# A change to a kernel

A Trainium2 kernel in Tile for eight cores. Each change is traced through the code before it is run; then its result is given, and at the end why.

## The inputs

From the reference program:

~~~python
kernel_name = 'mk_conv_seq_d1_conv_nchw16_fcec8b'
_drawn_inputs = setup_float32
def setup_float32(seed: int = 0):
    np.random.seed(seed)
    _w = jnp.asarray
    def _rec_inputs():
        import jax
        import jax.numpy as jnp
        _gk = jax.random.key(0)
        x = -0.003879 + 1.002 * jax.random.normal(jax.random.fold_in(_gk, 1), (1, 16, 88, 88), jnp.float32)
        return x
    x = _rec_inputs()
    def _L0_conv_setup():
        import jax, jax.numpy as jnp
        import numpy as np
        NMEM, NSEQ, C, WF, HF = (30, 16, 256, 22, 22)
        WL, HL = (88, 88)
        ALPHA = 20.0
        def _bilinear(x, size):
            return jax.image.resize(x, x.shape[:-2] + tuple(size), method='bilinear', antialias=False)
        key = jax.random.key(0)
        k1, k2, k3, k4 = jax.random.split(key, 4)
        return {'test_scores': jax.random.normal(k1, (1, NSEQ, WL, HL), jnp.float32), 'train_labels': jax.random.uniform(k2, (NMEM, NSEQ, WL, HL), jnp.float32), 'test_feat': jax.random.normal(k3, (1, NSEQ, C, WF, HF), jnp.float32), 'train_feats': jax.random.normal(k4, (NMEM, NSEQ, C, WF, HF), jnp.float32), 'softmax_temp': jnp.full((1,), 50.0, jnp.float32)}
    _L0_conv_all = _L0_conv_setup()
    _L0_conv_in = {k: v for k, v in _L0_conv_all.items() if k in ('train_labels', 'test_feat', 'train_feats', 'softmax_temp', )}
    del _L0_conv_all
    return {
        "x": x,
        "L0_conv_train_labels": _L0_conv_in["train_labels"],
        "L0_conv_test_feat": _L0_conv_in["test_feat"],
        "L0_conv_train_feats": _L0_conv_in["train_feats"],
        "L0_conv_softmax_temp": _L0_conv_in["softmax_temp"],
    }
def setup_float32(seed=0):
    import zlib
    import numpy as np
    out = dict(_drawn_inputs(seed))
    spreads = {}
    factors = {'L0_conv_train_labels': 6.938, 'L0_conv_test_feat': 6.713, 'L0_conv_train_feats': 6.945}
    for name, (base, spread) in spreads.items():
        noise = np.random.default_rng([zlib.crc32(name.encode()), seed]).standard_normal(out[name].shape)
        drawn = base * np.exp(spread * noise) if base else spread * noise
        out[name] = jnp.asarray(drawn.astype(out[name].dtype))
    for name, factor in factors.items():
        out[name] = (out[name] * factor).astype(out[name].dtype)
    return out
def setup_inputs():
    return {k: jnp.asarray(v).astype(jnp.bfloat16) for k, v in setup_float32(0).items()}
~~~

## The kernel

This version passes the check below.

~~~python
import ml_dtypes
import numpy as np
import concourse.tile as tile
from concourse import bass, mybir
BF = mybir.dt.bfloat16
F32 = mybir.dt.float32
ACT = mybir.ActivationFunctionType
ALU = mybir.AluOpType
AX = mybir.AxisListType
ET = mybir.EngineType
NM, NS, P2 = 30, 2, 484
NJ = NM * P2
NCH = 114
MAS = (30, 26)
MB = NM - MAS[1]
LATE = 10
IB = (0, 110, 228, 356)
E20 = float(np.exp(-20.0))
BATCHES = ((1,) * 14 + (4, 4, 4, 4), (4, 4, 4, 4, 4, 4, 4, 2))
GROUPS = (0, 3, 7, 11, 15, 22, 30, 38, 46, 54, 62, 70, 78, 86, 94, 102, 110, 114)
KW0 = 20
T_SAFE_BITS = 0x4270
ALL = ("core_a", "core_b", "hbm")
def input_shard_spec():
    return {
        "x": (None, ALL, None, None),
        "L0_conv_train_labels": (None, ALL, None, None),
        "L0_conv_test_feat": (None, ALL, None, None, None),
        "L0_conv_train_feats": (None, ALL, None, None, None),
    }
def _up_weights():
    u = np.zeros((22, 88), np.float32)
    for Y in range(88):
        src = (Y + 0.5) / 4 - 0.5
        y0 = int(np.floor(src))
        f = src - y0
        u[min(max(y0, 0), 21), Y] += 1 - f
        u[min(max(y0 + 1, 0), 21), Y] += f
    return u
def _row_plan():
    u = _up_weights()
    pairs, mats = [], []
    for x in range(22):
        rows = {}
        for y in range(22):
            i = x * 22 + y
            b = next((b for b in range(4) if IB[b] <= x * 22 and x * 22 + 22 <= IB[b] + 128), None)
            if b is None:
                b = next(b for b in range(4) if IB[b] <= i < IB[b] + 128)
            rows.setdefault(b, []).append((i - IB[b], y))
        out = []
        for b, lst in rows.items():
            m = np.zeros((128, 128), np.float32)
            for r, y in lst:
                m[r, :88] = u[y]
            out.append((b, len(mats)))
            mats.append(m)
        pairs.append(out)
    return pairs, np.stack(mats, 1)
def kernel(tc: tile.TileContext, ins: dict, outs: list) -> None:
    nc = tc.nc
    x_in = ins["x"]
    lab_in = ins["L0_conv_train_labels"]
    te_in = ins["L0_conv_test_feat"]
    tr_in = ins["L0_conv_train_feats"]
    temp_in = ins["L0_conv_softmax_temp"]
    out = outs[0]
    pairs, mats = _row_plan()
    n_mat = mats.shape[1]
    m_of = [(128 * k) // P2 for k in range(NCH)]
    m_end = [min(128 * k + 127, NJ - 1) // P2 for k in range(NCH)]
    def plan(ma):
        win = -(-ma // 2)
        k1 = max(k for k in range(NCH) if m_of[k] < ma)
        k_split = next(k for k in range(NCH) if m_of[k] < win <= m_end[k])
        n_slot = k1 + 2
        mk = np.zeros((128, n_slot, 32), np.float32)
        items = []
        for k in range(k1 + 1):
            m = (128 * k + np.arange(128)) // P2
            for mm in range(m_of[k], min(m_end[k] + 1, ma)):
                hit = (m == mm).astype(np.float32)
                slot = k if mm // win == m_of[k] // win else n_slot - 1
                c = 2 * (mm % win)
                mk[:, slot, c], mk[:, slot, c + 1] = 0.25 * hit, hit
            items.append((k, k, m_of[k] // win))
            if k == k_split:
                items.append((k, n_slot - 1, 1))
        groups = []
        for w in range(2):
            its = [it for it in items if it[2] == w]
            n = 4 * round(len(its) / 12)
            groups += [its[:n], its[n:2 * n], its[2 * n:]]
        return dict(ma=ma, win=win, k1=k1, k_split=k_split, n_slot=n_slot, mk=mk, groups=groups)
    pl = [plan(ma) for ma in MAS]
    kb = pl[1]["k1"]
    mk_b = np.zeros((128, NCH - kb, 4), np.float32)
    for k in range(kb, NCH):
        m = (128 * k + np.arange(128)) // P2
        for mm in range(max(m_of[k], MAS[1]), m_end[k] + 1):
            hit = (m == mm).astype(np.float32)
            c = 2 * (mm - m_of[k])
            mk_b[:, k - kb, c], mk_b[:, k - kb, c + 1] = 0.25 * hit, hit
    sel = np.zeros((128, 30), np.float32)
    for g in range(4):
        sel[32 * g:32 * g + 30] = np.eye(30)
    w0 = np.array([0.875, 0.625, 0.375, 0.125], np.float32)
    w1 = w0[::-1]
    wx = np.broadcast_to(np.stack([w0, w1])[None, :, None, :], (128, 2, 23, 4))
    wq = np.broadcast_to(np.stack([w0 * w0, 2 * w0 * w1, w1 * w1], 1)[None] / 29, (128, 4, 3))
    def const(name, a, dt=ml_dtypes.bfloat16):
        return nc.inline_tensor(np.ascontiguousarray(a.astype(dt)), name=name)
    u_d = const("c_up", mats)
    mka_d = [const(f"c_mask_a{s}", pl[s]["mk"]) for s in range(NS)]
    mkb_d = const("c_mask_b", mk_b)
    sel_d = const("c_sel", sel)
    id_d = const("c_ident", np.eye(128, dtype=np.float32))
    wx_d = const("c_wx", wx, np.float32)
    wq_d = const("c_wq", wq, np.float32)
    with (
        tc.sbuf_pool(name="cst", bufs=1) as cst,
        tc.sbuf_pool(name="feat", bufs=1) as feat,
        tc.sbuf_pool(name="sqp", bufs=1) as sqp,
        tc.sbuf_pool(name="ep", bufs=26) as ep,
        tc.sbuf_pool(name="sm", bufs=1) as sm,
        tc.tile_pool(name="dr", bufs=1, space=bass.MemoryType.DRAM) as drp,
        tc.psum_pool(name="ps", bufs=4) as psp,
        tc.psum_pool(name="acc", bufs=2) as accp,
        tc.psum_pool(name="nrm", bufs=1) as nrmp,
    ):
        te = cst.tile([128, NS, 2, P2], BF, name="te")
        tr = [feat.tile([128, 2, 128 * NCH], BF, name=f"tr{s}") for s in range(NS)]
        tcol = cst.tile([128, 1], BF, name="tcol")
        ones = cst.tile([128, 128], BF, name="ones")
        lab = [None, None]
        lt = [cst.tile([NCH, 128], BF, name=f"lt{s}") for s in range(NS)]
        zpad = cst.tile([1, NCH * 128 - NJ], BF, name="zpad")
        lsc = drp.tile([NS, NCH * 128], BF, name="lsc")
        wa = [None, None]
        wb = cst.tile([128, NCH - kb, 4], BF, name="wb")
        selt = cst.tile([128, 30], BF, name="selt")
        lb = [cst.tile([128, NCH], BF, name=f"lb{s}") for s in range(NS)]
        pfb = [cst.tile([128, 4, NM], F32, name=f"pfb{s}") for s in range(NS)]
        safe = cst.tile([128, 1], F32, name="safe")
        ident = cst.tile([128, 128], BF, name="ident")
        ut = cst.tile([128, n_mat, 128], BF, name="ut")
        wxt = cst.tile([128, 2, 23, 4], F32, name="wxt")
        wqt = cst.tile([128, 4, 3], F32, name="wqt")
        one = cst.tile([128, 1], F32, name="one")
        S = cst.tile([128, 25], F32, name="S")
        xs = cst.tile([88, NS, 88], BF, name="xs")
        rn = [cst.tile([128, NCH], F32, name=f"rn{s}") for s in range(NS)]
        te_src = te_in.rearrange("o s (h c) x y -> c (o s) h (x y)", h=2)
        starts = []
        for s in range(NS):
            m = 0
            starts.append([])
            for n in BATCHES[s]:
                starts[s].append((m, n))
                m += n
        def load(s, g, engs=None):
            m, n = starts[s][g]
            for h in range(2):
                (engs[h] if engs else nc.sync).dma_start(
                    out=tr[s][:, h, m * P2:(m + n) * P2].rearrange("c (m j) -> c m j", m=n),
                    in_=tr_in[m:m + n, s, h * 128:(h + 1) * 128].rearrange("m c x y -> c m (x y)"),
                )
        def load_lab(s, eng):
            lab[s] = cst.tile([60, 11, 2, 88], BF, name="lab")
            for yh in range(2):
                eng.dma_start(
                    out=lab[s][yh::2].rearrange("p y r x -> p y (r x)"),
                    in_=lab_in[:, s, 44 * yh:44 * yh + 44].rearrange("m (y q) x -> m y (q x)", q=4)[:, :, 88:264],
                )
        def lab_down(s):
            t1 = sm.tile([60, 22, 22], BF, name="t1")
            lv = lab[s].rearrange("p y r (x q) -> p (y r) x q", q=4)
            nc.gpsimd.tensor_tensor(out=t1[:], in0=lv[:, :, :, 1], in1=lv[:, :, :, 2], op=ALU.add)
            ld = sm.tile([60, 11, 22], BF, name="ld")
            tv = t1.rearrange("p (y r) x -> p y r x", r=2)
            nc.gpsimd.tensor_tensor(out=ld[:], in0=tv[:, :, 0], in1=tv[:, :, 1], op=ALU.add)
            lds[s] = ld
        lds = [None, None]
        def lab_out(s):
            nc.sync.dma_start(
                out=lsc[s, 0:NJ].rearrange("(p j) -> p j", p=60), in_=lds[s].rearrange("p y x -> p (y x)")
            )
        def lab_back(s):
            nc.sync.dma_start(out=lt[s][:], in_=lsc[s].rearrange("(k j) -> k j", j=128))
        nbank = nrmp.tile([128, 512], F32, name="nbank")
        H = P2 // 2
        ts = [cst.tile([128, 2, P2], BF, name=f"ts{s}") for s in range(NS)]
        tn_st = [None, None]
        def te_squares(s):
            te2 = sqp.tile([128, 2, P2], BF, name="te2", bufs=1)
            for h in range(2):
                nc.vector.tensor_mul(te2[:, h], te[:, s, h], te[:, s, h])
            tl = sqp.tile([128, P2], F32, name="tl", bufs=1)
            rt = sqp.tile([128, P2], F32, name="rt", bufs=1)
            tn_st[s] = (te2, [None, None], tl, rt)
        def te_sums(s, a):
            te2 = tn_st[s][0]
            tn = psp.tile([128, 512], F32, name="ps")
            for h in range(2):
                nc.tensor.matmul(
                    tn[:, :H], lhsT=ones[:], rhs=te2[:, h, a * H:a * H + H], start=h == 0, stop=h == 1
                )
            tn_st[s][1][a] = tn
        def te_ln(s, a):
            nc.scalar.activation(tn_st[s][2][:, a * H:a * H + H], tn_st[s][1][a][:, :H], ACT.Ln)
        def te_exp(s, a):
            c = slice(a * H, a * H + H)
            nc.scalar.activation(tn_st[s][3][:, c], tn_st[s][2][:, c], ACT.Exp, scale=-0.5)
        def te_norm(s):
            te2 = tn_st[s][0]
            tn = [psp.tile([128, 512], F32, name="ps") for a in range(2)]
            for h in range(2):
                for a in range(2):
                    nc.tensor.matmul(
                        tn[a][:, :H], lhsT=ones[:], rhs=te2[:, h, a * H:a * H + H], start=h == 0, stop=h == 1
                    )
            tn_st[s][1][:] = tn
            for a in range(2):
                te_ln(s, a)
            for a in range(2):
                te_exp(s, a)
        def te_scale(s):
            rt = tn_st[s][3]
            for h, y in ((0, slice(0, 11)), (0, slice(11, 22)), (1, slice(0, 22))):
                nc.vector.scalar_tensor_tensor(
                    out=ts[s][:, h].rearrange("p (x y) -> p x y", x=22)[:, :, y],
                    in0=te[:, s, h].rearrange("p (y x) -> p x y", y=22)[:, :, y],
                    scalar=tcol[:, 0:1],
                    in1=rt.rearrange("p (y x) -> p x y", y=22)[:, :, y],
                    op0=ALU.mult,
                    op1=ALU.mult,
                )
        def labels(s):
            lp = accp.tile([128, NCH], BF, name="lp", tag="accw", bufs=1)
            nc.tensor.transpose(lp[:], lt[s][:], ident[:NCH, :NCH])
            nc.vector.tensor_scalar_mul(lb[s][:], lp[:], safe[:, 0:1])
        def weigh(s, a, b):
            wn = wa[s].rearrange("p k (m t) -> p k m t", t=2)[:, a:b, :, 0]
            nc.vector.tensor_mul(wn, wn, lb[s][:, a:b].unsqueeze(2).to_broadcast([128, b - a, 16]))
        def weigh_rest(s):
            sl, ks = pl[s]["n_slot"] - 1, pl[s]["k_split"]
            wn = wa[s].rearrange("p k (m t) -> p k m t", t=2)[:, sl, :, 0]
            nc.vector.tensor_mul(wn, wn, lb[s][:, ks:ks + 1].to_broadcast([128, 16]))
            if s == 1:
                wn = wb.rearrange("p k (a b) -> p k a b", b=2)[:, :, :, 0]
                nc.vector.tensor_mul(wn, wn, lb[s][:, kb:].unsqueeze(2).to_broadcast([128, NCH - kb, 2]))
        nss = {}
        def norm_squares(s, g):
            c0, c1 = GROUPS[g], GROUPS[g + 1]
            a, b = c0 * 128, c1 * 128
            wd = b - a
            sq = sqp.tile([128, 2, 1024], BF, name="sq")
            ss = sqp.tile([128, 1024], BF, name="ss", bufs=4)
            for h in range(2):
                nc.vector.tensor_mul(sq[:, h, :wd], tr[s][:, h, a:b], tr[s][:, h, a:b])
            nc.vector.tensor_add(ss[:, :wd], sq[:, 0, :wd], sq[:, 1, :wd])
            nss[s, g] = ss
        def norm_sums(s, g):
            ss = nss.pop((s, g))
            c0, c1 = GROUPS[g], GROUPS[g + 1]
            n = c1 - c0
            npt = nbank[:, 128 * s + c0:128 * s + c1]
            for i in range(n):
                nc.tensor.matmul(
                    npt[:, i:i + 1], lhsT=ss[:, i * 128:(i + 1) * 128], rhs=ones[:, 0:1],
                    start=True, stop=True,
                )
            ln = sm.tile([128, 8], F32, name="ln", bufs=2)
            nc.scalar.activation(ln[:, :n], npt[:, :n], ACT.Ln)
            nss[s, g] = ln
        def norm_exp(s, g):
            c0, c1 = GROUPS[g], GROUPS[g + 1]
            ln = nss.pop((s, g))
            nc.scalar.activation(rn[s][:, c0:c1], ln[:, :c1 - c0], ACT.Exp, scale=-0.5)
        def true_max_softmax():
            f = tr[1].rearrange("p h j -> p (h j)")
            pos = 0
            def take(n, dt):
                nonlocal pos
                size = n * (2 if dt is F32 else 1)
                v = f[:, pos:pos + size]
                pos += size + size % 2
                return v.bitcast(F32) if dt is F32 else v
            onesf = take(128, F32)
            ten = take(2 * P2, BF).rearrange("p (h i) -> p h i", h=2)
            tex = take(2 * P2, BF).rearrange("p (h i) -> p h i", h=2)
            trm = take(2 * P2, BF).rearrange("p (h i) -> p h i", h=2)
            sqf = take(2 * P2, F32).rearrange("p (h i) -> p h i", h=2)
            rrep = take(P2, F32)
            lrow = take(22 * 2 * 88, BF).rearrange("p (y r x q) -> p (y r) x q", r=2, x=22, q=4)
            lcol = take(44 * 22, F32).rearrange("p (y r x) -> p y r x", r=2, x=22)
            lrep = take(P2, F32)
            lg = take(P2, F32)
            el = take(P2, F32)
            rtp = take(4, F32)
            small = take(4, F32)
            nc.vector.memset(onesf, 1.0)
            tf = take(2, F32)
            nc.vector.tensor_copy(tf[:, 0:1], tcol[:])
            with tc.For_i(0, NM, 1) as m:
                for s in range(NS):
                    nc.gpsimd.dma_start(out=ten, in_=te_src[:, s])
                    nc.gpsimd.dma_start(
                        out=trm,
                        in_=tr_in[bass.ds(m, 1), s].rearrange("m (h c) x y -> c (m h) (x y)", h=2),
                    )
                    for r in range(2):
                        nc.gpsimd.dma_start(
                            out=lrow.rearrange("p (y r) x q -> p y r (x q)", r=2)[:, :, r],
                            in_=lab_in[bass.ds(m, 1), s]
                            .rearrange("m (y q) x -> m y q x", q=4)[:, :, 1 + r]
                            .to_broadcast([128, 22, 88]),
                        )
                    nc.vector.tensor_copy(
                        tex.rearrange("p h (x y) -> p h x y", x=22),
                        ten.rearrange("p h (y x) -> p h x y", y=22),
                    )
                    nc.vector.tensor_mul(sqf, tex, tex)
                    rp = psp.tile([128, 512], F32, name="ps")
                    for b in range(4):
                        for h in range(2):
                            nc.tensor.matmul(
                                rp[:, b:b + 1], lhsT=sqf[:, h, IB[b]:IB[b] + 128], rhs=onesf[:, 0:1],
                                start=h == 0, stop=h == 1,
                            )
                    nc.scalar.activation(rtp, rp[:, 0:4], ACT.Ln)
                    nc.scalar.activation(rtp, rtp, ACT.Exp, scale=-0.5)
                    nc.vector.tensor_scalar_mul(rtp, rtp, tf[:, 0:1])
                    nc.vector.tensor_mul(sqf, trm, trm)
                    pn = psp.tile([128, 512], F32, name="ps")
                    for h in range(2):
                        nc.tensor.matmul(pn[:, :P2], lhsT=onesf, rhs=sqf[:, h], start=h == 0, stop=h == 1)
                    nc.scalar.activation(rrep, pn[:, :P2], ACT.Ln)
                    nc.scalar.activation(rrep, rrep, ACT.Exp, scale=-0.5)
                    nc.vector.tensor_add(
                        lcol.rearrange("p y r x -> p (y r) x"), lrow[:, :, :, 1], lrow[:, :, :, 2]
                    )
                    nc.vector.tensor_add(
                        lrep.rearrange("p (y x) -> p y x", x=22), lcol[:, :, 0], lcol[:, :, 1]
                    )
                    for b in range(4):
                        dp = psp.tile([128, 512], F32, name="ps")
                        for h in range(2):
                            nc.tensor.matmul(
                                dp[:, :P2], lhsT=tex[:, h, IB[b]:IB[b] + 128], rhs=trm[:, h],
                                start=h == 0, stop=h == 1,
                            )
                        nc.vector.scalar_tensor_tensor(
                            out=lg, in0=dp[:, :P2], scalar=rtp[:, b:b + 1], in1=rrep,
                            op0=ALU.mult, op1=ALU.mult,
                        )
                        nc.vector.reduce_max(small[:, 0:1], lg, axis=AX.X)
                        nc.vector.tensor_scalar_mul(small[:, 0:1], small[:, 0:1], -1.0)
                        nc.scalar.activation(
                            el, lg, ACT.Exp, bias=small[:, 0:1], accum_out=small[:, 1:2]
                        )
                        nc.vector.tensor_mul(lg, el, lrep)
                        nc.vector.reduce_sum(small[:, 2:3], lg, axis=AX.X)
                        nc.vector.reciprocal(small[:, 3:4], small[:, 1:2])
                        nc.vector.scalar_tensor_tensor(
                            out=pfb[s][:, b, bass.ds(m, 1)], in0=small[:, 2:3], scalar=0.25,
                            in1=small[:, 3:4], op0=ALU.mult, op1=ALU.mult,
                        )
            nc.vector.memset(tcol[:], 0.0)
            nc.vector.memset(safe[:], 0.0)
        accs = [[None, None], [None, None]]
        ets = {}
        def main_mm(s, k):
            p = psp.tile([128, 512], F32, name="ps")
            for h in range(2):
                nc.tensor.matmul(
                    p[:, :P2], lhsT=tr[s][:, h, k * 128:k * 128 + 128], rhs=ts[s][:, h],
                    start=h == 0, stop=h == 1,
                )
            e = ep.tile([128, P2], BF, name="e")
            nc.scalar.activation(e[:], p[:, :P2], ACT.Exp, scale=rn[s][:, k:k + 1])
            ets[s, k] = e
        accw = [None]
        def red_group(s, gi):
            P = pl[s]
            grp = P["groups"][gi]
            first, last = gi % 3 == 0, gi % 3 == 2
            if first:
                accw[0] = accp.tile([128, 512], F32, name="accw", bufs=1)
            for i, (k, slot, win) in enumerate(grp):
                g = i % 4
                nc.tensor.matmul(
                    accw[0][32 * g:32 * g + 32, :P2], lhsT=wa[s][:, slot, :], rhs=ets[s, k][:, :],
                    start=first and i < 4, stop=last and i >= len(grp) - 4,
                    tile_position=(0, 32 * g), skip_group_check=True,
                )
                if (k != P["k_split"] or slot == P["n_slot"] - 1) and (s, k) != (1, kb):
                    ets.pop((s, k))
        def flush_copy(s):
            t = sm.tile([128, 2, P2], BF, name="asb")
            nc.vector.tensor_copy(t[:, 0], accw[0][:, :P2])
            nc.vector.tensor_sub(t[:, 1], accw[0][:, :P2], t[:, 0])
            st[s]["asb"] = t
        def flush(s, w):
            ma, win = pl[s]["ma"], pl[s]["win"]
            lo, hi = 2 * win * w, min(2 * win * (w + 1), 2 * ma)
            if w == 0:
                accs[s][0] = accp.tile([128, 4, 2 * ma], F32, name="acc")
            for b in range(4):
                for h in range(2):
                    nc.tensor.matmul(
                        accs[s][0][:, b, lo:hi],
                        lhsT=st[s]["asb"][:, h, IB[b]:IB[b] + 128], rhs=selt[:, :hi - lo],
                        start=h == 0, stop=h == 1, skip_group_check=True,
                    )
        def red(k):
            e = ets.pop((1, k))
            if k == kb:
                accs[1][1] = accp.tile([128, 4, 2 * MB], F32, name="acc")
            m0 = max(m_of[k], MAS[1])
            c0, n = 2 * (m0 - m_of[k]), 2 * (m_end[k] - m0 + 1)
            lo = 2 * (m0 - MAS[1])
            for b in range(4):
                nc.tensor.matmul(
                    accs[1][1][:, b, lo:lo + n],
                    lhsT=e[:, IB[b]:IB[b] + 128], rhs=wb[:, k - kb, c0:c0 + n],
                    start=k == kb and b == 0, stop=k == NCH - 1 and b == 3, skip_group_check=True,
                )
        snd = [cst.tile([128, 88], BF, name=f"snd{s}") for s in range(NS)]
        st = [{}, {}]
        def bc(t, a):
            return t[:, a:a + 23].unsqueeze(2).to_broadcast([128, 23, 4])
        def probs(s, part, n):
            av = accs[s][part][:, :, 0:2 * n].rearrange("p b (m t) -> p b m t", t=2)
            rec = sm.tile([128, 4, n], F32, name=f"rec{part}")
            nc.vector.reciprocal(rec[:], av[:, :, :, 1])
            pm = sm.tile([128, 4, n], F32, name=f"pm{part}")
            nc.vector.tensor_mul(pm[:], av[:, :, :, 0], rec[:])
            return pm
        def upsample(v, x0, x1, d, n):
            for x in range(x0, x1):
                pr = pairs[min(max(x - 1, 0), 21)]
                for i, (b, idx) in enumerate(pr):
                    nc.tensor.matmul(
                        v[:, x - x0, :n], lhsT=ut[:, idx], rhs=d[:, b, :n],
                        start=i == 0, stop=i == len(pr) - 1,
                    )
        def tail_a1(s):
            t, ma = st[s], pl[s]["ma"]
            pm = probs(s, 0, ma)
            nc.vector.tensor_add(pm[:], pm[:], pfb[s][:, :, :ma])
            mu = sm.tile([128, 4], F32, name="mu")
            nc.vector.reduce_sum(mu[:], pm[:], axis=AX.X)
            nc.vector.tensor_scalar_mul(mu[:], mu[:], 1.0 / ma)
            d = sm.tile([128, 4, ma + 2], BF, name="d")
            nc.vector.tensor_tensor(
                out=d[:, :, :ma], in0=pm[:], in1=mu[:].unsqueeze(2).to_broadcast([128, 4, ma]), op=ALU.subtract
            )
            nc.vector.tensor_copy(d[:, :, ma], mu[:])
            nc.vector.tensor_tensor(out=d[:, :, ma + 1], in0=mu[:], in1=d[:, :, ma], op=ALU.subtract)
            t["d"] = d
            if s == 1:
                mub = sm.tile([128, 4, MB], F32, name="mub")
                nc.vector.tensor_tensor(
                    out=mub[:], in0=mu[:].unsqueeze(2).to_broadcast([128, 4, MB]), in1=pfb[s][:, :, ma:],
                    op=ALU.subtract,
                )
                t["mub"] = mub
        def tail_v(s, half):
            ma = pl[s]["ma"]
            if half == 0:
                st[s]["vs"] = sm.tile([128, 24, ma + 2], F32, name="vs")
            v = accp.tile([128, 12, ma + 2], F32, name="v", tag="accw", bufs=1)
            upsample(v, 12 * half, 12 * half + 12, st[s]["d"], ma + 2)
            nc.vector.tensor_copy(st[s]["vs"][:, 12 * half:12 * half + 12], v[:])
        def tmp(name):
            return sm.tile([128, 23, 4], F32, name=name)
        def tail_a2(s):
            t, ma, vs = st[s], pl[s]["ma"], st[s]["vs"]
            if s == 1:
                sab = sm.tile([128, 48, MB + 2], F32, name="sab")
                t["sab"] = sab
                ab = sab[:, :, MB]
            else:
                ab = t["ab"] = sm.tile([128, 48], F32, name="ab")
            pa = sm.tile([128, 24, ma], F32, name="pa")
            nc.gpsimd.tensor_tensor(out=pa[:], in0=vs[:, :, :ma], in1=vs[:, :, :ma], op=ALU.mult)
            pb = sm.tile([128, 23, ma], F32, name="pb", tag="pb")
            nc.vector.tensor_mul(pb[:], vs[:, 0:23, :ma], vs[:, 1:24, :ma])
            nc.vector.reduce_sum(ab[:, 1:47:2], pb[:], axis=AX.X)
            t["sum_a"] = (ab[:, 0:48:2], pa)
            M = sm.tile([128, 24], F32, name="M")
            nc.gpsimd.tensor_tensor(out=M[:], in0=vs[:, :, ma], in1=vs[:, :, ma + 1], op=ALU.add)
            q1, q2, um = tmp("q1"), tmp("q2"), tmp("um")
            nc.gpsimd.tensor_tensor(out=q1[:], in0=bc(M, 0), in1=wxt[:, 0], op=ALU.mult)
            nc.gpsimd.tensor_tensor(out=q2[:], in0=bc(M, 1), in1=wxt[:, 1], op=ALU.mult)
            nc.gpsimd.tensor_tensor(out=q1[:], in0=q1[:], in1=q2[:], op=ALU.add)
            nc.gpsimd.tensor_scalar_mul(um[:], q1[:], E20)
            t.update(um=um)
        def tail_a3(s):
            to, pa = st[s]["sum_a"]
            nc.vector.reduce_sum(to, pa[:], axis=AX.X)
            if s == 0:
                st[s]["mean"] = st[s]["um"]
                variance(s, st[s]["ab"])
        def window(t, dims):
            v = t[:, 0:1]
            return bass.AP(v.tensor, v.offset, [list(v.ap[0])] + dims)
        def variance(s, ab):
            o3, o = sm.tile([128, 23, 4, 3], F32, name="o3", tag="pb"), tmp("o")
            nc.vector.tensor_tensor(
                out=o3[:], in0=window(ab, [[2, 23], [0, 4], [1, 3]]), in1=window3(wqt), op=ALU.mult
            )
            nc.vector.reduce_sum(o[:], o3[:], axis=AX.X)
            st[s]["var"] = o
        def window3(w):
            return w[:].unsqueeze(1).to_broadcast([128, 23, 4, 3])
        def tail_b1():
            pm = probs(1, 1, MB)
            d4 = sm.tile([128, 4, MB], BF, name="d4")
            nc.vector.tensor_sub(d4[:], pm[:], st[1]["mub"][:])
            st[1]["d4"] = d4
        def tail_b2():
            t = st[1]
            sab = t["sab"]
            v = accp.tile([128, 24, MB], F32, name="v4", tag="accw", bufs=1)
            upsample(v, 0, 24, t["d4"], MB)
            ab = sm.tile([128, 48], F32, name="ab")
            va = sm.tile([128, 24, MB], F32, name="va")
            nc.scalar.copy(va[:], v[:])
            nc.vector.reduce_sum(S[:, :24], v[:], axis=AX.X)
            nc.scalar.activation(sab[:, 0:48:2, :MB], v[:], ACT.Square)
            nc.vector.tensor_mul(sab[:, 1:47:2, :MB], v[:, 0:23], va[:, 1:24])
            nc.vector.scalar_tensor_tensor(
                out=sab[:, :, MB + 1], in0=window(S, [[1, 24], [0, 2]]), scalar=-1.0 / NM,
                in1=window(S, [[1, 24], [1, 2]]), op0=ALU.mult, op1=ALU.mult,
            )
            nc.vector.reduce_sum(ab[:, :47], sab[:, :47], axis=AX.X)
            u1, u2, mean = tmp("u1"), tmp("u2"), tmp("mean")
            nc.gpsimd.tensor_tensor(out=u1[:], in0=bc(S, 0), in1=wxt[:, 0], op=ALU.mult)
            nc.gpsimd.tensor_tensor(out=u2[:], in0=bc(S, 1), in1=wxt[:, 1], op=ALU.mult)
            nc.gpsimd.tensor_tensor(out=u1[:], in0=u1[:], in1=u2[:], op=ALU.add)
            variance(1, ab)
            nc.vector.scalar_tensor_tensor(
                out=mean[:], in0=u1[:], scalar=E20 / NM, in1=t["um"][:], op0=ALU.mult, op1=ALU.add
            )
            t["mean"] = mean
        def tail_b3(s):
            t = st[s]
            c = tmp("c")
            nc.scalar.activation(c[:], t["var"][:], ACT.Ln, bias=one[:, 0:1])
            nc.scalar.activation(c[:], c[:], ACT.Exp, scale=-1.0)
            nc.scalar.activation(c[:], c[:], ACT.Exp, scale=20.0)
            nc.vector.tensor_mul(c[:], c[:], t["mean"][:])
            nc.vector.tensor_add(
                snd[s][:88], c.rearrange("p k t -> p (k t)")[:88, 2:90], xs[:, s]
            )
        outv = out.rearrange("o (r s) y x -> s y (o r) x", r=8)
        def exchange(s):
            every = cst.tile([128, 8, 88], BF, name=f"every{s}")
            with tc.collective(replica_groups=[list(range(8))], shared_outs=[every[:88]], sems=1) as cc:
                (recv,) = cc.sems
                cc.remote_dma_broadcast_einops(every[:88], snd[s][:88], remote_sem=recv, repeat="R p f -> S p R f")
                cc.wait_inc(recv, 16, acquire=[every[:88]])
            nc.sync.dma_start(out=outv[s], in_=every[:88])
        with tc.manual_schedule(engines={ET.PE, ET.Activation, ET.SP, ET.DVE, ET.Pool}):
            nc.vector.memset(ones[:], 1.0)
            for h in range(2):
                nc.sync.dma_start(out=te[:, 0, h], in_=te_src[:, 0, h])
            load(0, 0)
            load_lab(0, nc.sync)
            load(0, 1)
            nc.scalar.preload_act_table_set("natural_log_exp_and_others")
            nc.gpsimd.dma_start(out=tcol[:], in_=temp_in[:].unsqueeze(0).to_broadcast([128, 1]))
            nc.vector.memset(safe[:], 1.0)
            nc.vector.memset(one[:], 1.0)
            nc.vector.memset(S[:], 0.0)
            for s in range(NS):
                nc.vector.memset(pfb[s][:], 0.0)
            bits = nc.values_load(
                temp_in[:].unsqueeze(0).bitcast(mybir.dt.uint16), min_val=0, max_val=65535
            )
            with tc.If((bits & 0x7FFF) > T_SAFE_BITS, preferred_fallthrough_block=False):
                true_max_softmax()
            def keep_warm(n):
                warm = psp.tile([128, 512], F32, name="warm", tag="ps")
                for i in range(n):
                    nc.tensor.matmul(warm[:, :128], lhsT=ones[:], rhs=ones[:], start=True, stop=True)
            nc.gpsimd.memset(zpad[:], 0.0)
            for s in range(NS):
                for h in range(2):
                    nc.gpsimd.memset(tr[s][:, h, NJ:], 1.0)
            for s in range(NS):
                nc.gpsimd.dma_start(out=lsc[s:s + 1, NJ:], in_=zpad[:])
            for g in range(2, 4):
                load(0, g)
            nc.sync.dma_start(out=ident[:], in_=id_d[:])
            wa[0] = cst.tile([128, pl[0]["n_slot"], 32], BF, name="wa")
            nc.sync.dma_start(out=wa[0][:, :KW0], in_=mka_d[0][:, :KW0])
            lab_down(0)
            lab_out(0)
            for g in range(4, 6):
                load(0, g)
            lab_back(0)
            for g in range(6, 10):
                load(0, g)
            nc.sync.dma_start(out=wa[0][:, KW0:58], in_=mka_d[0][:, KW0:58])
            for g in range(10, 14):
                load(0, g)
            nc.sync.dma_start(out=selt[:], in_=sel_d[:])
            nc.sync.dma_start(out=te[:, 1], in_=te_src[:, 1])
            for g in range(14, len(starts[0])):
                load(0, g)
                if g == 14:
                    nc.sync.dma_start(out=wa[0][:, 58:], in_=mka_d[0][:, 58:])
            load_lab(1, nc.sync)
            lab_down(1)
            nc.sync.dma_start(out=wb[:], in_=mkb_d[:])
            nc.sync.dma_start(out=ut[:], in_=u_d[:])
            nc.sync.dma_start(out=wxt[:], in_=wx_d[:])
            nc.sync.dma_start(out=wqt[:], in_=wq_d[:])
            nc.sync.dma_start(out=xs[:], in_=x_in.rearrange("o s y x -> y (o s) x"))
            for g in range(len(starts[1])):
                load(1, g)
                if g == 0:
                    lab_out(1)
                if g == 1:
                    lab_back(1)
            te_squares(0)
            keep_warm(9)
            te_norm(0)
            norm_squares(0, 0)
            te_scale(0)
            keep_warm(12)
            norm_sums(0, 0)
            norm_exp(0, 0)
            keep_warm(4)
            for g in range(1, 5):
                norm_squares(0, g)
            LAG = 3
            order = [(s, k) for s in range(NS) for k in range(NCH)]
            events = {}
            def at(n, f, *a):
                events.setdefault(n, []).append((f, a))
            W0 = 13
            at(W0, labels, 0)
            for s in range(NS):
                for g in range(len(GROUPS) - 1):
                    n = s * NCH + GROUPS[g]
                    if n >= 22:
                        at(max(n - 14, 8), norm_squares, s, g)
                    if n:
                        at(n - (2 if n <= 15 else 4), norm_sums, s, g)
                        at(n - (1 if n <= 15 else 3), norm_exp, s, g)
            at(40, te_squares, 1)
            for a in range(2):
                at(50 + 8 * a, te_sums, 1, a)
                at(51 + 8 * a, te_ln, 1, a)
                at(54 + 8 * a, te_exp, 1, a)
            at(66, te_scale, 1)
            at(W0, weigh, 0, 0, KW0)
            at(26, weigh, 0, KW0, 58)
            at(45, weigh, 0, 58, NCH)
            at(46, weigh_rest, 0)
            at(64, labels, 1)
            def load_wa():
                wa[1] = cst.tile([128, pl[0]["n_slot"], 32], BF, name="wa")
                nc.sync.dma_start(out=wa[1][:, :pl[1]["n_slot"]], in_=mka_d[1][:])
            gq = [(s, gi) for s in range(NS) for gi in range(6)]
            rq = list(range(kb, NCH))
            def reduce_ready(n):
                while gq and n >= max(gq[0][0] * NCH + pl[gq[0][0]]["groups"][gq[0][1]][-1][0] + LAG, W0 + 6):
                    s, gi = gq.pop(0)
                    red_group(s, gi)
                    if gi % 3 == 2:
                        flush_copy(s)
                        at(n + 3, flush, s, gi // 3)
                    if gi == 5:
                        at(n + 3, tail_a1, s)
                        at(n + 9 - s, tail_v, s, 0)
                        at(n + (12, 9)[s], tail_v, s, 1)
                        at(n + (12, 9)[s], tail_a2, s)
                        if s == 0:
                            at(n + 12, tail_a3, s)
                            load_wa()
                            at(n + 10, weigh, 1, 0, 20)
                            at(n + 18, weigh, 1, 20, 58)
                            at(n + 20, weigh, 1, 58, kb + 1)
                            at(n + 20, weigh_rest, 1)
                            at(n + 24, tail_b3, 0)
                            at(n + 28, exchange, 0)
                while rq and n >= NCH + rq[0] + LAG and not gq and (rq[0] < NCH - LATE or n >= NS * NCH):
                    red(rq.pop(0))
            for n, (s, k) in enumerate(order):
                main_mm(s, k)
                for f, a in events.get(n, ()):
                    f(*a)
                reduce_ready(n)
            reduce_ready(NS * NCH + LAG)
            tail_b1()
            tail_a3(1)
            tail_b2()
            tail_b3(1)
            exchange(1)
~~~

## The check

Each version is built for the chip and then run in the instruction-level simulator with its race detector on. The run must end, and the outputs must be finite and agree with the reference within bounds. A version can fail by a data race, a semaphore race, a deadlock, NaN or inf, wrong values, a read of memory that it has not written, or a refusal by the build. The simulator fills memory that was never written with NaN and refuses most reads of bytes that still belong to an earlier tile. Tile gives a tile its slot at its first write; tiles of one tag take their slots in the order in which the code first writes them, while other ready work may be reordered; a deadlock over slots is found when the kernel is built.

## Change 1, to the kernel above

~~~diff
--- before.py
+++ after.py
@@ -146,7 +146,6 @@
         ut = cst.tile([128, n_mat, 128], BF, name="ut")
         wxt = cst.tile([128, 2, 23, 4], F32, name="wxt")
         wqt = cst.tile([128, 4, 3], F32, name="wqt")
-        one = cst.tile([128, 1], F32, name="one")
         S = cst.tile([128, 25], F32, name="S")
         xs = cst.tile([88, NS, 88], BF, name="xs")
         rn = [cst.tile([128, NCH], F32, name=f"rn{s}") for s in range(NS)]
@@ -430,11 +429,11 @@
         st = [{}, {}]
         def bc(t, a):
             return t[:, a:a + 23].unsqueeze(2).to_broadcast([128, 23, 4])
-        def probs(s, part, n):
-            av = accs[s][part][:, :, 0:2 * n].rearrange("p b (m t) -> p b m t", t=2)
-            rec = sm.tile([128, 4, n], F32, name=f"rec{part}")
+        def probs(s, n):
+            av = accs[s][0][:, :, 0:2 * n].rearrange("p b (m t) -> p b m t", t=2)
+            rec = sm.tile([128, 4, n], F32, name="rec0")
             nc.vector.reciprocal(rec[:], av[:, :, :, 1])
-            pm = sm.tile([128, 4, n], F32, name=f"pm{part}")
+            pm = sm.tile([128, 4, n], F32, name="pm0")
             nc.vector.tensor_mul(pm[:], av[:, :, :, 0], rec[:])
             return pm
         def upsample(v, x0, x1, d, n):
@@ -447,7 +446,7 @@
                     )
         def tail_a1(s):
             t, ma = st[s], pl[s]["ma"]
-            pm = probs(s, 0, ma)
+            pm = probs(s, ma)
             nc.vector.tensor_add(pm[:], pm[:], pfb[s][:, :, :ma])
             mu = sm.tile([128, 4], F32, name="mu")
             nc.vector.reduce_sum(mu[:], pm[:], axis=AX.X)
@@ -483,10 +482,12 @@
                 ab = sab[:, :, MB]
             else:
                 ab = t["ab"] = sm.tile([128, 48], F32, name="ab")
-            pa = sm.tile([128, 24, ma], F32, name="pa")
-            nc.gpsimd.tensor_tensor(out=pa[:], in0=vs[:, :, :ma], in1=vs[:, :, :ma], op=ALU.mult)
-            pb = sm.tile([128, 23, ma], F32, name="pb", tag="pb")
-            nc.vector.tensor_mul(pb[:], vs[:, 0:23, :ma], vs[:, 1:24, :ma])
+            pa = sm.tile([128, 24, ma + 1], F32, name="pa")
+            nc.gpsimd.memset(pa[:, :, ma], 29.0)
+            nc.gpsimd.tensor_tensor(out=pa[:, :, :ma], in0=vs[:, :, :ma], in1=vs[:, :, :ma], op=ALU.mult)
+            pb = sm.tile([128, 23, ma + 1], F32, name="pb", tag="pb")
+            nc.vector.memset(pb[:, :, ma], 29.0)
+            nc.vector.tensor_mul(pb[:, :, :ma], vs[:, 0:23, :ma], vs[:, 1:24, :ma])
             nc.vector.reduce_sum(ab[:, 1:47:2], pb[:], axis=AX.X)
             t["sum_a"] = (ab[:, 0:48:2], pa)
             M = sm.tile([128, 24], F32, name="M")
@@ -516,9 +517,14 @@
         def window3(w):
             return w[:].unsqueeze(1).to_broadcast([128, 23, 4, 3])
         def tail_b1():
-            pm = probs(1, 1, MB)
+            av = accs[1][1][:, :, 0:2 * MB].rearrange("p b (m t) -> p b m t", t=2)
+            dm = sm.tile([128, 4, MB], F32, name="dm")
+            nc.vector.tensor_mul(dm[:], av[:, :, :, 1], st[1]["mub"][:])
+            rec = sm.tile([128, 4, MB], F32, name="rec1")
+            nc.vector.reciprocal(rec[:], av[:, :, :, 1])
+            nc.vector.tensor_sub(dm[:], av[:, :, :, 0], dm[:])
             d4 = sm.tile([128, 4, MB], BF, name="d4")
-            nc.vector.tensor_sub(d4[:], pm[:], st[1]["mub"][:])
+            nc.vector.tensor_mul(d4[:], dm[:], rec[:])
             st[1]["d4"] = d4
         def tail_b2():
             t = st[1]
@@ -527,10 +533,10 @@
             upsample(v, 0, 24, t["d4"], MB)
             ab = sm.tile([128, 48], F32, name="ab")
             va = sm.tile([128, 24, MB], F32, name="va")
-            nc.scalar.copy(va[:], v[:])
+            nc.vector.tensor_copy(va[:], v[:])
             nc.vector.reduce_sum(S[:, :24], v[:], axis=AX.X)
-            nc.scalar.activation(sab[:, 0:48:2, :MB], v[:], ACT.Square)
-            nc.vector.tensor_mul(sab[:, 1:47:2, :MB], v[:, 0:23], va[:, 1:24])
+            nc.scalar.activation(sab[:, 0:48:2, :MB], va[:], ACT.Square)
+            nc.vector.tensor_mul(sab[:, 1:47:2, :MB], va[:, 0:23], va[:, 1:24])
             nc.vector.scalar_tensor_tensor(
                 out=sab[:, :, MB + 1], in0=window(S, [[1, 24], [0, 2]]), scalar=-1.0 / NM,
                 in1=window(S, [[1, 24], [1, 2]]), op0=ALU.mult, op1=ALU.mult,
@@ -548,7 +554,7 @@
         def tail_b3(s):
             t = st[s]
             c = tmp("c")
-            nc.scalar.activation(c[:], t["var"][:], ACT.Ln, bias=one[:, 0:1])
+            nc.scalar.activation(c[:], t["var"][:], ACT.Ln)
             nc.scalar.activation(c[:], c[:], ACT.Exp, scale=-1.0)
             nc.scalar.activation(c[:], c[:], ACT.Exp, scale=20.0)
             nc.vector.tensor_mul(c[:], c[:], t["mean"][:])
@@ -573,7 +579,6 @@
             nc.scalar.preload_act_table_set("natural_log_exp_and_others")
             nc.gpsimd.dma_start(out=tcol[:], in_=temp_in[:].unsqueeze(0).to_broadcast([128, 1]))
             nc.vector.memset(safe[:], 1.0)
-            nc.vector.memset(one[:], 1.0)
             nc.vector.memset(S[:], 0.0)
             for s in range(NS):
                 nc.vector.memset(pfb[s][:], 0.0)
~~~

### Trace

1. The diff, hunk by hunk.
 - `one` ([128,1] F32, pool cst) is no longer allocated.
 - `probs` loses `part`; it uses `accs[s][0]` and tags `rec0`, `pm0`.
 - `tail_a1` calls `probs(s, ma)`.
 - `tail_a2`: `pa` and `pb` grow by one column, set to 29.0 on Pool and DVE.
 - `tail_b1`: `pm1` goes; new `dm` and an inline `rec1`; the subtraction comes before the multiply by the reciprocal.
 - `tail_b2`: the copy to `va` moves from Activation to DVE; Square and the cross product read `va` instead of PSUM `v`.
 - `tail_b3`: `Ln` loses `bias=one`. The memset of `one` is deleted.

2. Leftover uses of removed names. The only reader of `one` was the `Ln` in `tail_b3`, now `nc.scalar.activation(c[:], t["var"][:], ACT.Ln)`. The callers of `probs` were `tail_a1` and `tail_b1`; the first passes two arguments and the second no longer calls it. No name dangles.

3. Is the +1 that `bias` supplied restored for both sequences? `wq` holds w0², 2·w0·w1, w1², each over 29, and w0+w1 = 1 (0.875+0.125, 0.625+0.375), so the three weights add to 1/29. If all three `ab` entries are raised by 29, `o` rises by exactly 29/29 = 1. The window `[[2,23],[0,4],[1,3]]` reads index 2x+r, from 0,1,2 at x=0, through 22,23,24 at x=11, to 44,45,46 at x=22. All of 0..46 must carry 29 once.

4. Sequence 0: ma=30. Even entries come from `reduce_sum(to, pa[:])`, where `pa` is [128,24,31] with column 30 equal to 29. Odd entries 1..45 come from `pb` [128,23,31], likewise. `1:47:2` has 23 entries, matching. Each index 0..46 gets 29 once; index 47 is never written in this tile and never read. The sum is right.

5. Sequence 1: ma=26, MB=4. `ab = sab[:, :, MB]` receives those sums in column 4. Then `reduce_sum(ab[:, :47], sab[:, :47])` adds columns 0..3 (squares or products), column 4 (with 29), and column 5 (`-S S/NM`). Is 29 counted twice? Only column 4 holds it, so each of the 47 rows gets it once. `variance(1, ab)` then yields 1 + var. Row 47 of column 4 is unwritten, but `:47` stops before it.

6. Precision of folding the one in: the sum near 29 is rounded in fp32, around 1e-6 absolute, then divided by 29, so about 1e-7 relative to 1. `1+var` in fp32 already rounds at that level. `exp(20*exp(-ln))` magnifies it 20 times or so, to a few 1e-6, far below the bf16 output. `pa`, `pb`, `o3`, `wqt` are all F32.

7. Are the new columns written before the full reads? `nc.gpsimd.memset(pa[:, :, ma], 29.0)` and the Pool product into `pa[:, :, :ma]` cover all ma+1 columns before DVE reads `pa[:]` in `tail_a3`. For `pb` the memset and `tensor_mul` on DVE precede `reduce_sum`. Dependencies on these tiles are tracked by the framework, which generates the semaphores, and the two writes do not overlap. Both are SBUF, legal for Pool and DVE.

8. Slot order. Tag `pa`, one slot: tile 0 is last read in `tail_a3(0)` at n+12 of sequence 0; tile 1 is first written by the Pool memset in `tail_a2(1)`, far later. Tag `pb` goes pb(0), o3(0), pb(1), o3(1): pb(0)'s `reduce_sum` comes before `variance(0)`, o3(0)'s `reduce_sum` is inside `variance(0)`, and pb(1)'s memset is in `tail_a2(1)`. Each first write follows the previous tile's last read in the order of the code, so no cycle over slots arises.

9. `tail_b1`: dm = den·mub; rec = 1/den; dm = num − dm; d4 = dm·rec. This equals num/den − mub, the old `pm − mub`. Could the magnitudes break? Exponents are at most about 50 by cosine times temperature 50, so den is about 5e21 per term at most, well inside fp32; the error relative to num stays near 2^-24. `d4` is bf16 as before. In-place `dm` is exactly aligned elementwise. Each instruction has only one PSUM tensor: `av[...1]` with SBUF `mub`, then `av[...0]` with SBUF `dm`. The Trainium skill's PSUM page allows at most one PSUM tensor input on VectorE, so this is legal.

10. Is `accs[1][1]` complete first? `reduce_ready(NS*NCH+LAG)` drains `rq` before `tail_b1`, and `wb` covers `lo` up to 8 columns of [128,4,8]. `mub` is written in `tail_a1(1)`. Every byte has a writer.

11. `tail_b2`: `nc.vector.tensor_copy(va[:], v[:])` writes 24×4 fp32. Square on ScalarE reads `va` and writes `sab[:, 0:48:2, :4]`; DVE writes `sab[:, 1:47:2, :4]` from `va[:, 0:23]` and `va[:, 1:24]`, 23 rows each. The rows are disjoint. Both SBUF inputs start at partition 0, so the skill's two-input quadrant hang does not apply. `v` is now read only by DVE, so the former two-engine reading of its PSUM bank disappears. No race remains here.

12. Space, rounding each tile to 32 B. `tr`: 2×58368 = 116736. `e`: 26×992 = 25792. sqp: 3×1952+4096+4×2048 = 18144.
 cst before: te 3872, tcol 32, ones 256, wa 115×64 = 7360, lab 3872, lt 512, zpad 160, wb 128, selt 64, lb 512, pfb 960, safe 32, ident 256, ut 24×256 = 6144, wxt 736, wqt 64, one 32, S 128, xs 352, rn 960, ts 3904, snd 384, every 2816: 33536.
 sm before: t1 992, ld 512, ln 64, asb 1952, rec0 and pm0 960, mu 32, d 256, mub 64, vs 3072, sab 1152, ab 192, pa 2880, pb 2784, M 96, eight temporaries 3072, rec1 and pm1 128, d4 32, va 384: 18624.
 The total is 212832.

13. The change: `pa` 24·31·4 = 2976 (+96), `pb` 23·31·4 = 2852, rounded to 2880 (+96), `dm` replaces `pm1` at 64 (0), `one` gone (−32). Net +160 gives 212992 bytes. The skill's SBUF page gives 224 KiB less 16 KiB of scratch, about 208 KiB = 212992. Does it overflow? By this sum it fits with nothing to spare. The allocator's own rounding and any hidden constant are not printed, so a refusal cannot be excluded, but the figures do not show one.

14. Forecast. The arithmetic closes through weights summing to 1/29 and one 29 per row, and slots, operands and writers close. The riskiest new access is the whole-row read of widened `pa`, closed by `nc.gpsimd.memset(pa[:, :, ma], 29.0)`. The remaining doubt is the full SBUF, which the removal of `one` brings exactly to the limit. The version is expected to pass.

Verdict before the run: it passes the check (chance of passing: 85 in 100).

### Result

The version was refused by the build.

~~~text
ValueError: Not enough space for pool "sm" with 18.375 kb per partition, max_allocated=0 in MemoryType.SB. There was 18.21875 kb per partition left
Pool allocated at kernel.py:145
~~~

## Trying a fix

The message asks 18.375 kb (18816 bytes) per partition for pool `sm` and finds 18.21875 kb (18656) left: 160 bytes short. Recounted, `sm` held 18624 before the change. The 29.0 columns widen `pa` from 2880 to 2976 and `pb` from 2784 to 2880, which makes 18816; `dm` only takes the 64 bytes of `pm1`. Dropping `one` returned 32 bytes, so the old remainder was 18624, exactly full. The other SBUF pools hold 194176, so the room is 212832, not the 212992 of step 13. A repair must free 160 bytes while keeping both columns. `u1` has its own 384-byte slot, though Pool's last use of `q1`, in `tail_a2(1)`, comes before Pool first writes `u1` in `tail_b2`. One shared tag suffices.

~~~diff
--- before.py
+++ after.py
@@ -543,5 +543,5 @@
             )
             nc.vector.reduce_sum(ab[:, :47], sab[:, :47], axis=AX.X)
-            u1, u2, mean = tmp("u1"), tmp("u2"), tmp("mean")
+            u1, u2, mean = tmp("q1"), tmp("u2"), tmp("mean")
             nc.gpsimd.tensor_tensor(out=u1[:], in0=bc(S, 0), in1=wxt[:, 0], op=ALU.mult)
             nc.gpsimd.tensor_tensor(out=u2[:], in0=bc(S, 1), in1=wxt[:, 1], op=ALU.mult)
~~~

Removing the `u1` slot leaves `sm` at 18816 − 384 = 18432 bytes against 18656, with 224 spare. The slot holds q1(0), q1(1), then `u1`; the last read of q1(1) is `tensor_scalar_mul` into `um`, earlier on Pool, so no slot cycle arises, and `um` has its own tag. The default tag must follow the given name, as the earlier byte count implies. The remaining risk is a numerical or ordering fault hidden by the refusal; steps 3 to 11 leave little room for one. Chance of passing: 92 in 100.

The patched version passed the check.

The pass confirms that one slot of 384 bytes shared by `q1` and `u1` closes the shortage, with 224 bytes to spare by the count; it does not say what holds the last 160 bytes below 208 KiB, and the patched version was not run on a chip. The patch cures the fault and keeps every hunk. It gives up only `u1`'s own slot; the earlier uses of the shared `q1` slot precede `u1` on Pool anyway. `u2` could share with `q2` likewise.

## Why change 1 failed

The rule is that `sm`, the last SBUF pool opened, must fit in what the pools before it leave; the build's message states that remainder. The trace counted the growth rightly, but set it against a rounded limit.

Before the change these lines were protected by `pa` and `pb` being `ma` columns wide: `sm` then took exactly what was left, with no slack. Any net growth, even one step of 32 bytes, would have been refused.

On a chip. The build refuses this version, so no program exists and nothing reaches a chip.

The trace in hindsight. Step 13 went wrong: "By this sum it fits with nothing to spare." Its tile sums were right, its growth of 96 and 96 in `sm` included. It treated the SBUF page's "≈208 KiB" as exactly 212992 bytes, where the build allowed 160 fewer. What takes those 160 bytes is not printed, and the message does not name it.

The printed code did show a net growth of 160 bytes against a budget known only approximately, in a kernel already at 212832. A total equal to a rounded limit was evidence against a pass, yet step 14 turned it into an 85 percent pass. Step 14 also ranked the widened `pa` read as the riskiest access, when the size of `pa` was what mattered. The patched version passed with the widened columns, the reordered `tail_b1` and the reads of `va` in place, so steps 3 to 5 and 7 to 11 hold.

To carry over. When a change widens or adds tiles in a kernel whose SBUF pools already come within a few hundred bytes of 208 KiB, compare the net growth in 32-byte steps with the slack, and treat "≈208 KiB usable" as an approximate ceiling that the build may undercut.
